# A change to a kernel

A Trainium2 kernel in Tile for eight cores. Each change is traced through the code before it is run; then its result is given, and at the end why.

## The inputs

From the reference program:

~~~python
kernel_name = 'mk_xattn_ffn_d2_seqx_r8_aa58ba'
~~~

The reference program's inputs, by name, type and shape, before any split over the cores:

~~~text
x: bfloat16 [16, 128, 256]
ctx_2048: bfloat16 [16, 128, 256]
mask_Bx1x2048_fk1: bfloat16 [16, 1, 256]
L0_xattn_ssm_kernel: bfloat16 [16, 256]
L0_xattn_D: bfloat16 [16]
L0_ffn_wa: bfloat16 [256, 16]
L0_ffn_rg: bfloat16 [16, 256, 128]
L0_ffn_rgb: bfloat16 [16, 128]
L0_ffn_rw1: bfloat16 [16, 256, 128]
L0_ffn_rb1: bfloat16 [16, 128]
L0_ffn_rw2: bfloat16 [16, 128, 256]
L0_ffn_rb2: bfloat16 [16, 256]
L0_ffn_sg: bfloat16 [2, 256, 128]
L0_ffn_sgb: bfloat16 [2, 128]
L0_ffn_sw1: bfloat16 [2, 256, 128]
L0_ffn_sb1: bfloat16 [2, 128]
L0_ffn_sw2: bfloat16 [2, 128, 256]
L0_ffn_sb2: bfloat16 [2, 256]
L1_xattn_Wq: bfloat16 [128, 128]
L1_xattn_bq: bfloat16 [128]
L1_xattn_Wk: bfloat16 [128, 128]
L1_xattn_bk: bfloat16 [128]
L1_xattn_Wv: bfloat16 [128, 128]
L1_xattn_bv: bfloat16 [128]
L1_ffn_W_fc: bfloat16 [1024, 256]
L1_ffn_W_proj: bfloat16 [256, 1024]
~~~

## The kernel

This version passes the check below. Parts that the changes do not touch are left out, as marked.

~~~python
import concourse.bass as bass
from concourse import mybir
BF = mybir.dt.bfloat16
F32 = mybir.dt.float32
FH = mybir.dt.float16
TSC = 1.0 / 32.0
EUL = 2.718281828459045
ALU = mybir.AluOpType
ACTF = mybir.ActivationFunctionType
AX = mybir.AxisListType
ALLG = [list(range(8))]
NEG = 1.0e6
BIG = 1.0e18
SCL = 8.0 ** -0.5
def input_shard_spec():
    B = ("core_a", "core_b", "hbm")
    return {
        "x": (B, None, None),
        "ctx_2048": (B, None, None),
        "mask_Bx1x2048_fk1": (B, None, None),
        "L1_ffn_W_fc": (B, None),
        "L1_ffn_W_proj": (None, B),
    }
def _ap(ap, dims, off=0):
    return bass.AP(ap.tensor, ap.offset + off, [list(ap.ap[0])] + [list(d) for d in dims])
GENOME = {}
class Bank:
    def __init__(self):
        self.users, self.tile, self.left, self.hold = [], None, 0, {}
    def f32(self, *shape):
        return self._v(self.tile, shape)
    def as_(self, dt, *shape):
        return self._v(self.tile.bitcast(dt), shape)
    def _v(self, ap, shape):
        n = 1
        for d in shape:
            n *= d
        ap = ap[:, 0:n]
        if len(shape) == 1:
            return ap
        names = [f"a{i}" for i in range(len(shape))]
        return ap.rearrange("p (" + " ".join(names) + ") -> p " + " ".join(names), **{n_: d for n_, d in zip(names, shape)})
class Op:
    __slots__ = ("eng", "dur", "fn", "deps", "succ", "alloc", "banks", "prio", "ready", "need", "idx", "lat", "bias", "start", "cls", "name", "mode",
                 "alts", "alt", "lat0")
class Plan:
    CROSS, SAME = 100.0, 127.0
    CAPS = {"x0": 3, "x1": 3, "S": 3, "E": 4, "F": 2}
    def __init__(self):
        self.ops, self.keys, self.bias, self.tag = [], {}, 0.0, {}
        self.all_banks = []
    def add(self, eng, dur, fn, r=(), w=(), a=(), alloc=(), after=(), lat=0.0, cls=None, mode="f", alts=()):
        o = Op()
        o.cls, o.mode, o.name = cls, mode, [k for k in tuple(w) + tuple(a) if isinstance(k, str)]
        o.alts, o.alt, o.alloc, o.idx, o.lat0, o.bias = ((eng, float(dur), fn),) + tuple(alts), 0, tuple(alloc), len(self.ops), lat, self.bias
        deps = set(after)
        for k in r:
            st = self.keys.setdefault(k, [[], [], []])
            deps.update(st[1])
            st[2].append(o)
        for k in a:
            st = self.keys.setdefault(k, [[], [], []])
            deps.update(st[0])
            deps.update(st[2])
            st[1].append(o)
        for k in w:
            st = self.keys.setdefault(k, [[], [], []])
            deps.update(st[1])
            deps.update(st[2])
            self.keys[k] = [[o], [o], []]
        deps.discard(o)
        o.deps, o.succ = sorted(deps, key=lambda d: d.idx), []
        for d in o.deps:
            d.succ.append(o)
        o.banks = tuple(dict.fromkeys(self.tag.get(k, k) for k in tuple(r) + tuple(w) + tuple(a) if isinstance(self.tag.get(k, k), Bank)))
        for b in o.banks:
            if not b.users:
                self.all_banks.append(b)
            b.users.append(o)
        self.ops.append(o)
        return o
    def order(self, nbanks, genome):
        for o in self.ops:
            o.alt = genome[o.idx][1] % len(o.alts) if genome else 0
            o.eng, o.dur, o.fn = o.alts[o.alt]
            o.need, o.ready, o.lat = len(o.deps), 0.0, o.lat0
        for b in self.all_banks:
            b.left, b.hold = len(b.users), {}
        for o in reversed(self.ops):
            o.prio = o.dur + o.lat + max([s_.prio + (self.SAME if s_.eng == o.eng else self.CROSS) for s_ in o.succ], default=0.0)
        for o in self.ops:
            o.prio = 1.0e6 - o.idx if o.eng == "D" else o.prio + o.bias + (genome[o.idx][0] if genome else 0.0)
        free = [(0.0, i) for i in range(nbanks)]
        clock, pend = {}, {}
        for e in "VSGTD":
            clock[e], pend[e] = 0.0, []
        for o in self.ops:
            if o.need == 0:
                pend[o.eng].append(o)
        res, flight, xfer = [], [], 0.0
        bar = next(o for o in self.ops if "scr" in o.name)
        blocked = True
        pmode = "f"
        held = {c: 0 for c in self.CAPS}
        self.occ = [[] for _ in range(nbanks + 1)]
        left = len(self.ops)
        choice = {}
        dirty = set("VSGTD")
        while left:
            best = None
            for e in "VSGTD":
                lst = pend[e]
                if not lst:
                    continue
                if e not in dirty and e != "T":
                    c = choice[e]
                    if c is not None and (best is None or c[0] < best[0]):
                        best = c
                    continue
                cand = []
                ck = clock[e]
                for o in lst:
                    if e == "D" and blocked and o.idx > bar.idx:
                        continue
                    t = ck if ck > o.ready else o.ready
                    for b in o.banks:
                        for e2, te in b.hold.items():
                            if e2 != e and te + self.CROSS > t:
                                t = te + self.CROSS
                    if o.alloc:
                        n = len(o.alloc)
                        if len(free) < n or (o.cls and held[o.cls] + n > self.CAPS[o.cls]):
                            continue
                        t = max(t, free[n - 1][0])
                    cand.append((t, o))
                choice[e] = None
                dirty.discard(e)
                if not cand:
                    continue
                t, o = min(cand, key=lambda c: (c[0], -c[1].prio, c[1].idx))
                while True:
                    near = [c for c in cand if c[1].prio > o.prio and c[0] <= t + 60.0 + (0.6 * o.dur if c[1].prio > o.prio + 2000.0 else 0.0)]
                    if not near:
                        break
                    t, o = max(near, key=lambda c: (c[1].prio, -c[1].idx))
                choice[e] = (t, o)
                if best is None or t < best[0]:
                    best = (t, o)
            assert best is not None, "no operation can run"
            t, o = best
            e = o.eng
            dirty.add(e)
            pend[e].remove(o)
            for b in o.alloc:
                x = free.pop(0)
                b.tile, b.t0, b.cls = x[1], t, o.cls
                if o.cls:
                    held[o.cls] += 1
            if e == "T":
                if o.mode != pmode:
                    o.dur += 109.0
                pmode = o.mode
            end = t + o.dur
            if e == "D":
                xfer = max(t + 1030.0, xfer) + o.dur
                end = t + 379.0
                o.lat = xfer + 1070.0 - end
                flight.append(xfer + 1070.0)
                if len(flight) >= 8:
                    end = max(end, flight[-8])
            clock[e] = end
            o.start = t
            if o is bar:
                blocked = False
            res.append(o)
            left -= 1
            for b in o.banks:
                b.hold[e] = end
                for u in b.users:
                    dirty.add(u.eng)
                b.left -= 1
                if b.left == 0:
                    tf = max([u.start + u.dur for u in b.users]) + self.CROSS
                    if b.tile <= nbanks:
                        free.append((tf, b.tile))
                        free.sort()
                        self.occ[b.tile].append((b.t0, tf))
                    if b.cls:
                        held[b.cls] -= 1
            for s_ in o.succ:
                s_.need -= 1
                s_.ready = max(s_.ready, o.start + 379.0 + o.lat + self.CROSS if e == "D" else 0.0, end + (0.0 if e == "D" else o.lat) + (self.SAME if s_.eng == e else self.CROSS))
                if s_.need == 0:
                    pend[s_.eng].append(s_)
                    dirty.add(s_.eng)
        res.sort(key=lambda o: (o.start, o.idx))
        return res
def kernel(tc, ins, outs):
    nc = tc.nc
    V, S, G, T = nc.vector, nc.scalar, nc.gpsimd, nc.tensor
    ins = {k: v[tuple([slice(None)] * len(v.shape))] for k, v in ins.items()}
    out = outs[0][:, :, :]
    from contextlib import ExitStack
    with ExitStack() as es:
        cp = es.enter_context(tc.tile_pool(name="cp", bufs=1))
        ps = es.enter_context(tc.tile_pool(name="ps", bufs=1, space=bass.MemoryType.PSUM))
        dr = es.enter_context(tc.tile_pool(name="dr", bufs=1, space=bass.MemoryType.DRAM))
        P = Plan()
        NB = 6
        def ct(shape, dt, name):
            return cp.tile(shape, dt, name=name)
        def dve(dur, fn, **k):
            return P.add("V", dur, fn, **k)
        def act(dur, fn, **k):
            return P.add("S", dur, fn, **k)
        def pool(dur, fn, **k):
            return P.add("G", dur, fn, **k)
        def pe(dur, fn, **k):
            return P.add("T", dur, fn, **k)
        def cpy(n, dst, src, half=False, eng="S", **k):
            o = [("S", 50.0 + 0.836 * n, lambda: S.copy(dst(), src())), ("V", (65.0 + 0.52 * n) if half else (65.0 + 1.045 * n), lambda: V.tensor_copy(dst(), src()))]
            if eng == "V":
                o.reverse()
            return P.add(*o[0], alts=o[1:], **k)
        def dma(nbytes, dst, src, w, r=()):
            return P.add("D", max(nbytes / 330.0, 70.0), lambda: nc.sync.dma_start(out=dst, in_=src), w=w, r=r, lat=2000.0)
        def dmas(dst, src, w, nb=8192):
            return dma(nb, dst, src, w)
# ... lines 229 to 232 left out
        scr = dr.tile([16, 384], BF, name="scr")
        cscr = dr.tile([16, 128], BF, name="cscr")
# ... lines 235 to 251 left out
        def load_chunk(kind, st, n):
            nm = f"{kind}{st}"
            g_t = ct([128, n, 2, 128], BF, "wg" + nm)
            u_t = ct([128, n, 2, 128], BF, "wu" + nm)
            d_t = ct([128, n, 256], BF, "wd" + nm)
            for t_, key in ((g_t, "g"), (u_t, "w1")):
                src = ins[f"L0_ffn_{kind}{key}"][st:st + n]
                dma(65536 * n, t_[:].rearrange("p e k f -> p e (k f)"), src.rearrange("e (p k) f -> p e (k f)", k=2), [key + nm])
            dma(65536 * n, d_t[:], ins[f"L0_ffn_{kind}w2"][st:st + n].rearrange("e f d -> f e d"), ["w2" + nm])
            for j in range(n):
                e = st + j + (2 if kind == "r" else 0)
                wmap[e] = (g_t, u_t, d_t, j, nm)
# ... lines 264 to 274 left out
        WA = ct([128, 2, 16], BF, "WA")
# ... lines 276 to 294 left out
        for i in range(8, 16, 4):
            load_chunk("r", i, 4)
        ident = ct([128, 128], BF, "ident")
        identh = ct([128, 128], FH, "identh")
        id32 = ct([128, 128], FH, "id32")
        ones = ct([128, 512], BF, "ones")
        nhalf = ct([128, 1], F32, "nhalf")
        eul = ct([128, 16], F32, "eul")
        sel = ct([128, 16, 128], BF, "sel")
        acc = ps.tile([128, 2, 256], F32, name="acc")
        avt = ps.tile([128, 2, 256], F32, name="avt")
        banks = [ps.tile([128, 512], F32, name=f"bank{i}")[:, :] for i in range(NB)]
# ... lines 307 to 311 left out
        P.bias = 60000.0
        pool(130, lambda: G.memset(ident[:], 0.0), w=["ident"])
        pool(300, lambda: G.affine_select(out=ident[:], in_=ident[:], compare_op=ALU.not_equal, fill=1.0, base=0,
                                          pattern=[[-1, 128]], channel_multiplier=1), w=["ident"])
        dve(102, lambda: V.tensor_copy(identh[:], ident[:]), r=["ident"], w=["identh"])
        dve(102, lambda: V.tensor_scalar(id32[:], ident[:], 1.0 / TSC, None, ALU.mult), r=["ident"], w=["id32"])
        dve(541, lambda: V.memset(ones[:], 1.0), w=["ones"])
        dve(20, lambda: V.memset(nhalf[:], -0.5), w=["nhalf"])
        P.bias = 0.0
# ... lines 321 to 323 left out
        dve(108, lambda: V.memset(e0[0:1, :], 1.0), w=["e0"])
        zt = ct([128, 128], BF, "zt")
        dve(50, lambda: V.memset(zt[:], 0.0), w=["zt"])
        epsl = ct([128, 2], F32, "epsl")
        dve(20, lambda: V.memset(epsl[:, 0:1], 1e-5), w=["epsl"])
# ... lines 329 to 355 left out
        def to_l(src, skeys, dst, dkey, lb, second):
            bk = Bank()
            def f():
                for b in range(2):
                    T.transpose(bk.as_(FH, 2, 128)[:, b, :], src[:, b, lb * 128:(lb + 1) * 128], identh[:])
            pe(220, f, r=list(skeys) + ["identh"], w=[bk], alloc=[bk])
            pv = lambda: bk.as_(FH, 32, 8)
            dv = dst[:, lb, :, :, :].rearrange("p b h i -> p (b h) i")
            cpy(256, lambda: dv[:, :, 0:8], pv, True, r=[bk], w=[dkey + "a"])
            cpy(256, lambda: dv[:, :, 8:16], pv, True, second, r=[bk], w=[dkey + "b"])
# ... lines 366 to 368 left out
                def f(mb=mb, b=b):
                    base = ce[:, mb, b, :, :]
                    in0 = _ap(base, [[16, 16], [0, 8], [1, 8]])
                    in1 = _ap(base, [[16, 16], [1, 8], [1, 8]])
                    V.tensor_tensor(kv[:, mb, :, b, :].rearrange("p h (d i) -> p h d i", d=8), in0, in1, ALU.mult)
# ... lines 374 to 379 left out
        P.bias = 0.0
        pe(263, lambda: T.matmul(acc[:].rearrange("p b l -> p (b l)"), lhsT=ident[:], rhs=xs[:].rearrange("p b l -> p (b l)"),
                                 start=True, stop=False, skip_group_check=True), r=["ident", "xs"], w=["acc0", "acc1"])
        ys = ct([128, 2, 16, 2, 64], FH, "ys")
        for hq in range(4):
            for lb in range(2):
                bk = Bank()
                def f(hq=hq, lb=lb, bk=bk):
                    yp = bk.f32(4, 2, 64)
                    for hh in range(4):
                        h = hq * 4 + hh
                        o = yp[:, hh, :, :]
                        if lb == 0:
                            T.matmul(o, lhsT=Tt[:, h, 0:128], rhs=kv[:, 0, h, :, :], start=True, stop=True)
                        else:
                            T.matmul(o, lhsT=Tt[:, h, 128:256], rhs=kv[:, 0, h, :, :], start=True, stop=False)
                            T.matmul(o, lhsT=Tt[:, h, 0:128], rhs=kv[:, 1, h, :, :], start=False, stop=True)
# ... lines 397 to 407 left out
                    def f(eng=V, b=b, lb=lb, hf=hf):
                        in0 = ys[:, lb, 8 * hf:8 * hf + 8, b, :].rearrange("p h (d j) -> p d h j", d=8)
                        in1 = _ap(qe[:, lb, b, 8 * hf:8 * hf + 8, :], [[1, 8], [16, 8], [1, 8]])
                        eng.tensor_tensor(P1[:, b, lb, :, 8 * hf:8 * hf + 8, :], in0, in1, ALU.mult)
                    dve(335, f, alts=[("G", 1230.0, lambda f=f: f(G))], r=[f"ys{lb}{2 * hf}", f"ys{lb}{2 * hf + 1}", f"qe{lb}a", f"qe{lb}b"], w=[f"P1{b}{lb}{hf}"])
                def f(b=b, lb=lb):
                    for d in range(8):
                        T.matmul(acc[:, b, lb * 128:(lb + 1) * 128], lhsT=P1[:, b, lb, d, :, :].rearrange("p h j -> p (h j)"),
                                 rhs=id32[:], start=False, stop=(lb == 1 and d == 7), skip_group_check=True)
# ... lines 417 to 420 left out
        def f(bkb=bkb):
            for q in range(9):
                T.transpose(bkb.as_(BF, 9, 4)[:, q, :], rows[:, q, :], ident[0:4, 0:4])
        pe(300, f, r=["rowsg0", "rowsg1", "rowsb10", "rowsb11", "ident"], w=[bkb], alloc=[bkb])
        dve(110, lambda bkb=bkb: V.tensor_copy(bc[:], bkb.as_(BF, 9, 4)), r=[bkb], w=["bc"])
        bk = Bank()
        pe(60, lambda bk=bk: T.transpose(bk.as_(BF, 4), mblk[:], ident[0:4, 0:4]), r=["mblk", "ident"], w=[bk], alloc=[bk])
        dve(80, lambda bk=bk: V.tensor_copy(colb[:], bk.as_(BF, 4)), r=[bk], w=["colb"])
        ind = ct([128, 2, 128], BF, "ind")
# ... lines 430 to 443 left out
        def moe_in(b):
# ... lines 445 to 447 left out
            def f():
                for k in range(2):
                    T.transpose(bk.as_(FH, 2, 128)[:, k, :], xn[:, b, :].rearrange("p (d k) -> p k d", k=2)[:, k, :], identh[:])
            pe(220, f, r=[k_("xn"), "identh"], w=[bk], alloc=[bk])
            cpy(256, lambda: xnT[:, b, :, :], lambda: bk.as_(FH, 2, 128), True, r=[bk], w=[k_("xnT")])
            def f():
                for k in range(2):
                    T.matmul(bl.f32(16), lhsT=xnT[:, b, k, :], rhs=WA[:, k, :], start=(k == 0), stop=(k == 1))
            pe(200, f, r=[k_("xnT"), "WA"], w=[bl], alloc=[bl])
            lg, sg = pr[:, b, 1, :], rp[:, b, 0:2]
            dve(81, lambda: V.tensor_copy(lg, bl.f32(16)), r=[bl], w=[k_("lg")])
            dve(85, lambda: V.max(m8[:, b, :], lg), r=[k_("lg")], w=[k_("m8")])
            dve(69, lambda: V.tensor_scalar(sg, m8[:, b, 0:2], -1.0, 85.0, ALU.mult, ALU.min), r=[k_("m8")], w=[k_("sg")])
            pool(664, lambda: G.tensor_tensor(sg, eul[:, 0:2], sg, ALU.pow), r=["eul"], w=[k_("sg")])
# ... lines 462 to 472 left out
            dve(146, lambda: V.scalar_tensor_tensor(cmb[:, b, 2:18], lg, dsum[:, b, 2:3], pr[:, b, 0, :], ALU.add, ALU.mult),
                r=[k_("lg"), k_("w2_"), k_("mk"), "cmbo"], w=[k_("cmb")])
            pe(70, lambda: T.transpose(bm.as_(BF, 128)[0:18, :], cmb[:, b, :], ident[:]), r=[k_("cmb"), "ident"], w=[bm], alloc=[bm])
            dve(131, lambda: V.tensor_copy(cT[0:18, b, :], bm.as_(BF, 128)[0:18, :]), r=[bm], w=[k_("cT")])
            P.bias -= 14000.0
# ... lines 478 to 483 left out
                def f(q=q, bq=bq):
                    for j in range(4):
                        T.matmul(bq.f32(4, 128)[:, j, :], lhsT=sel[:, q * 4 + j, :], rhs=cT[:, b, :], start=True, stop=True)
# ... lines 487 to 500 left out
            def f():
                if b:
                    T.matmul(bk.f32(2, 256)[:, 1, :], lhsT=urow[:, q, :], rhs=ind[:].rearrange("k i t -> k (i t)"), start=True, stop=False,
                             skip_group_check=True)
                for gu, t_ in ((1, u_t), (0, g_t)):
                    for i in range(2):
                        for k in range(2):
                            T.matmul(bk.f32(2, 2, 128)[:, gu, i, :], lhsT=t_[:, j + i, k, :], rhs=xnT[:, b, k, :],
                                     start=(k == 0 and not (b and gu)), stop=(k == 1), skip_group_check=(b == 1))
# ... lines 510 to 547 left out
        def attn_prep():
# ... lines 549 to 553 left out
            def f():
                for i in range(3):
                    T.transpose(bk.as_(BF, 3, 128)[:, i, :], wqkv[:, i, :], ident[:])
            pe(320, f, r=["wqkv0", "wqkv1", "wqkv2", "ident"], w=[bk], alloc=[bk])
            cpy(128, lambda: WvT[:], lambda: bk.as_(BF, 3, 128)[:, 2, :], True, r=[bk], w=["WvT"])
            for p in range(2):
# ... lines 560 to 578 left out
            def f():
                for v in range(4):
                    T.matmul(bv.f32(4)[:, v:v + 1], lhsT=rr(vrow, v), rhs=ones[0:1, 0:1], start=True, stop=True)
            pe(60, f, r=["vrow", "ones"], w=[bv], alloc=[bv])
            dve(70, lambda: V.tensor_copy(vsel[:], bv.f32(4)), r=[bv], w=["vsel"])
            for p in range(2):
                bK = Bank()
                def f(p=p, bK=bK):
                    kps = bK.f32(512)
                    T.matmul(kps, lhsT=rr(WkA, p), rhs=cs[:].rearrange("c b s -> c (b s)"), start=True, stop=False)
                    T.matmul(kps, lhsT=rr(bkA, p), rhs=om[:].rearrange("o b s -> o (b s)"), start=False, stop=True)
# ... lines 590 to 601 left out
            def f():
                vps = bV.f32(4, 128)
                T.matmul(vps, lhsT=e0[:], rhs=brow[:, 2, :].unsqueeze(1).to_broadcast([128, 4, 128]), start=True,
                         stop=False, skip_group_check=True)
                for i in range(4):
                    T.matmul(vps[:, i, :], lhsT=cs[:, i // 2, (i % 2) * 128:(i % 2) * 128 + 128], rhs=WvT[:], start=False,
                             stop=(i == 3), skip_group_check=True)
# ... lines 609 to 624 left out
        def ternary():
            dve(598, lambda: V.tensor_reduce(tsum[:], wt[:], AX.X, ALU.add, apply_absolute_value=True), r=["wt0", "wt1"], w=["tsum"])
            dve(75, lambda: V.tensor_scalar(tsc[:], tsum[:], 1.0 / 64.0, None, ALU.mult), r=["tsum"], w=["tsc"])
            dve(75, lambda: V.tensor_scalar(tsc[:], tsc[:], 1e-8, None, ALU.max), w=["tsc"])
            dve(75, lambda: V.tensor_scalar(tth[:, 0, :], tsc[:], 0.501953125, None, ALU.mult), r=["tsc"], w=["tth0"])
            dve(75, lambda: V.tensor_scalar(tth[:, 1, :], tsc[:], -0.501953125, None, ALU.mult), r=["tsc"], w=["tth1"])
# ... lines 631 to 641 left out
            def f():
                for i in range(4):
                    T.transpose(bk.as_(BF, 4, 128)[:, i, :], tn[:, 2 * i:2 * i + 2, :].rearrange("p a b -> p (a b)"), ident[:])
            pe(430, f, r=["tn", "ident"], w=[bk], alloc=[bk])
            cpy(512, lambda: wsend[:], lambda: bk.as_(BF, 512), True, r=[bk], w=["wsend"])
        def share(after):
            def f():
                with tc.collective(replica_groups=ALLG, shared_outs=[wall[:]], sems=1) as cc:
                    (rv,) = cc.sems
                    cc.remote_dma_broadcast_einops(wall[:], wsend[:], remote_sem=rv, repeat="R p f -> S p R f")
                    cc.wait_inc(rv, 16, acquire=[wall[:]])
            return pool(5000, f, r=["wsend"], w=["wall"], after=after)
# ... lines 654 to 656 left out
        NM = ct([128, 2, 2, 2, 2, 4, 2, 16], BF, "NM")
# ... lines 658 to 662 left out
        for b in range(2):
            for p in range(2):
                pool(455, lambda b=b, p=p: G.memset(NM[:, b, p, :, :, :, :, :], 0.0), w=[f"NMz{b}{p}"])
        def attn_q(b):
            layernorm(acc[:, b, :], f"acc{b}", t3[:, b, :], f"t3{b}", on_act=True)
            cpy(256, lambda: x2[:, b, :], lambda: acc[:, b, :], r=[f"acc{b}"], w=[f"x2{b}"])
            bk = Bank()
            def f():
                for p in range(2):
                    T.matmul(bk.f32(2, 256)[:, p, :], lhsT=rr(WqA, p), rhs=t3[:, b, :], start=True, stop=False)
                    T.matmul(bk.f32(2, 256)[:, p, :], lhsT=rr(bqA, p), rhs=ones[:, 0:256], start=False, stop=True)
            pe(524, f, r=["WqA", "bqA", f"t3{b}", "ones"], w=[bk], alloc=[bk])
            cpy(512, lambda: Qs[:, b, :, :], lambda: bk.f32(2, 256), r=[bk], w=[f"Qs{b}"])
        def attn_max(b, p, v):
            nmk = []
            for w_ in (v, v + 2):
                bks = [Bank(), Bank()]
                def f(w_=w_, bks=bks):
                    for tb in range(2):
                        for hf in range(2):
                            sl = slice(64 * hf, 64 * hf + 64)
                            T.matmul(bks[hf].f32(2, 256)[:, tb, :], lhsT=Qs[sl, b, p, tb * 128:tb * 128 + 128], rhs=Kv[sl, p, w_, b, :],
                                     start=True, stop=True)
                pe(262, f, r=[f"Qs{b}", f"Kv{p}{w_}"], w=bks, alloc=bks, cls="S", mode="r")
                P.bias -= 12000.0
                k = f"NM{b}{p}{w_}"
                nmk.append(k)
                nmk.append(k + "x")
                for hf in range(2):
                    dve(598, lambda w_=w_, hf=hf, bk_=bks[hf]: V.tensor_reduce(
                        NM[:, b, p, v, :, 2 * hf + w_ // 2, v, 8], bk_.f32(2, 256), AX.X, ALU.max, negate=True),
                        r=[bks[hf], f"NMz{b}{p}"], w=[k + ("x" if hf else "")])
                P.bias += 12000.0
            bk = Bank()
            P.bias += 4000.0
            def f():
                q2 = bk.f32(256)
                T.matmul(q2, lhsT=ident[:], rhs=Qs[:, b, p, :], start=True, stop=False, skip_group_check=True)
                for tb in range(2):
                    T.matmul(q2[:, tb * 128:tb * 128 + 128], lhsT=NM[:, b, p, v, tb, :, :, :].rearrange("t g v j -> t (g v j)"), rhs=ident[:],
                             start=False, stop=(tb == 1), skip_group_check=True)
            pe(263, f, r=nmk + ["ident", f"NMz{b}{p}", f"Qs{b}"], w=[bk], alloc=[bk])
            cpy(256, lambda: Qf[:, b, p, v, :], lambda: bk.f32(256), r=[bk], w=[f"Qf{b}{p}{v}"])
            P.bias -= 4000.0
        def attn_start(b):
            pe(263, lambda: T.matmul(avt[:].rearrange("p n t -> p (n t)"), lhsT=e0[:],
                                     rhs=dini[:, b, :, :].rearrange("o n t -> o (n t)"), start=True, stop=False, skip_group_check=True),
               r=["e0", "dini"], w=["av"])
        def attn_exp(b, p, v, after):
            if b == 0 and p == 0:
                pes = Tt[:, 8 * v:8 * v + 8, :].rearrange("p (g s) t -> p g s t", g=4)
            elif b == 0:
                pes = P1[:, v, :, :, :, :].rearrange("p l d h j -> p (l d h j)").bitcast(BF).rearrange("p (g s t) -> p g s t", g=4, s=2)
            elif p == 0:
                pes = kv[:, v, :, :, :].rearrange("p h b i -> p (h b i)").bitcast(BF).rearrange("p (g s t) -> p g s t", g=4, s=2)
            else:
                pes = ys[:, v, :, :, :].rearrange("p h b i -> p (h b i)").bitcast(BF).rearrange("p (g s t) -> p g s t", g=4, s=2)
            for w2 in range(2):
                bks = [Bank(), Bank()]
                w_ = 2 * w2 + v
                def f(w_=w_, bks=bks):
                    for sb in range(2):
                        for hf in range(2):
                            sl = slice(64 * hf, 64 * hf + 64)
                            T.matmul(bks[hf].f32(2, 256)[:, sb, :], lhsT=Kv[sl, p, w_, b, sb * 128:sb * 128 + 128], rhs=Qf[sl, b, p, v, :],
                                     start=True, stop=True)
                pe(262, f, r=[f"Qf{b}{p}{v}", f"Kv{p}{w_}"], w=bks, alloc=bks, after=after, cls="E", mode="r")
                for hf in range(2):
                    g = 2 * hf + w2
                    act(478, lambda g=g, bk=bks[hf], pes=pes: S.activation(pes[:, g, :, :], bk.f32(2, 256), ACTF.Exp, scale=SCL),
                        r=[bks[hf]], w=[f"pe{b}{p}{v}{g}"], after=after)
            r_ = 2 * p + v
            last = (p == 1 and v == 1)
            def f(v=v, pes=pes, r_=r_, last=last):
                for sb in range(2):
                    for n in range(2):
                        for g in range(4):
                            lhsT = Vp[:, 2 * b + sb, g, r_, :] if n == 0 else Op[:, r_, :]
                            T.matmul(avt[32 * g:32 * g + 32, n, :], lhsT=lhsT, rhs=pes[:, g, sb, :],
                                     start=False, stop=last and sb == 1, skip_group_check=True)
            pe(524, f, r=[f"pe{b}{p}{v}{g}" for g in range(4)] + [f"Vp{2 * b}", f"Vp{2 * b + 1}", "Op"], a=["av"], mode="c")
        def attn_out(b):
            ld = ct([128, 256], F32, f"ld{b}")
            le = ct([128, 256], F32, f"le{b}")
            act(264, lambda: S.activation(ld[:], avt[:, 1, :], ACTF.Ln), r=["av"], w=[f"ld{b}"])
            act(264, lambda: S.activation(le[:], ld[:], ACTF.Exp, scale=-1.0), r=[f"ld{b}"], w=[f"le{b}"])
            dve(335, lambda: V.tensor_tensor(le[:], avt[:, 0, :], le[:], ALU.mult), r=["av"], w=[f"le{b}"])
            dve(330, lambda: V.tensor_tensor(x3[:, b, :], le[:], x2[:, b, :], ALU.add), r=[f"le{b}", f"x2{b}"], w=[f"x3{b}"])
        def ffn(b):
            st = ct([128, 6], F32, f"stf{b}")
            mv = ct([128, 2], F32, f"mvf{b}")
            ls = ct([128, 2], F32, f"lsf{b}")
            dve(333, lambda: V.bn_stats(st[:], x3[:, b, :]), r=[f"x3{b}"], w=[f"stf{b}"])
            dve(75, lambda: V.bn_aggr(mv[:], st[:]), r=[f"stf{b}"], w=[f"mvf{b}"])
            act(141, lambda: S.activation(ls[:, 0:1], mv[:, 1:2], ACTF.Ln, bias=epsl[:, 0:1]), r=[f"mvf{b}", "epsl"], w=[f"lsf{b}0"], after=[etab])
            act(141, lambda: S.activation(ls[:, 1:2], ls[:, 0:1], ACTF.Exp, scale=-0.5), r=[f"lsf{b}0"], w=[f"lsf{b}1"])
            dve(323, lambda: V.tensor_scalar(x4n[:, b, :], x3[:, b, :], mv[:, 0:1], ls[:, 1:2], ALU.subtract, ALU.mult),
                r=[f"x3{b}", f"mvf{b}", f"lsf{b}1"], w=[f"x4n{b}"])
            bk = Bank()
            def f():
                for k in range(2):
                    T.transpose(bk.as_(FH, 2, 128)[:, k, :], x4n[:, b, k * 128:(k + 1) * 128], identh[:])
            pe(140, f, r=[f"x4n{b}", "identh"], w=[bk], alloc=[bk])
            xT = ct([128, 2, 128], FH, f"xT{b}")
            cpy(256, lambda: xT[:], lambda: bk.as_(FH, 2, 128), True, r=[bk], w=[f"xT{b}"])
            rl = ct([128, 8, 128], BF, f"rl{b}")
            hh = ct([128, 8, 128], BF, f"hh{b}")
            hs = ct([128, 8, 128], BF, f"hs{b}")
            bs, bo = Bank(), Bank()
            for qt in range(4):
                bz = Bank()
                sl = slice(qt * 2, qt * 2 + 2)
                kk = f"{b}{qt}"
                def f(qt=qt, bz=bz):
                    for j in range(2):
                        hb = qt * 2 + j
                        for k in range(2):
                            T.matmul(bz.f32(2, 128)[:, j, :], lhsT=wall[:, hb, k * 128:(k + 1) * 128], rhs=xT[:, k, :],
                                     start=(k == 0), stop=(k == 1))
                pe(264, f, r=["wall", f"xT{b}"], w=[bz], alloc=[bz], cls="F")
                sq1 = lambda eng, sl=sl: eng.tensor_tensor(hh[:, sl, :], rl[:, sl, :], rl[:, sl, :], ALU.mult)
                sq = lambda eng, sl=sl: eng.tensor_tensor(hs[:, sl, :], hh[:, sl, :], hh[:, sl, :], ALU.mult)
                rf = [("S", 264.0, lambda sl=sl, bz=bz: S.activation(rl[:, sl, :], bz.f32(2, 128), ACTF.Relu)),
                      ("V", 333.0, lambda sl=sl, bz=bz: V.tensor_scalar(rl[:, sl, :], bz.f32(2, 128), 0.0, None, ALU.max))]
                if b and qt % 2:
                    rf.reverse()
                P.add(*rf[0], alts=rf[1:], r=[bz], w=["rl" + kk])
                for src_, dst_, nm_ in ((rl, hh, "hh"), (hh, hs, "hs")):
                    sqs = [("G", 625.0, lambda sl=sl, a_=src_, d_=dst_: G.tensor_tensor(d_[:, sl, :], a_[:, sl, :], a_[:, sl, :], ALU.mult)),
                           ("V", 200.0, lambda sl=sl, a_=src_, d_=dst_: V.tensor_tensor(d_[:, sl, :], a_[:, sl, :], a_[:, sl, :], ALU.mult)),
                           ("S", 307.0, lambda sl=sl, a_=src_, d_=dst_: S.activation(d_[:, sl, :], a_[:, sl, :], ACTF.Square))]
                    k0 = 0 if b == 0 else (1 if nm_ == "hh" else 2)
                    sqs = [sqs[k0]] + [x for i_, x in enumerate(sqs) if i_ != k0]
                    P.add(*sqs[0], alts=sqs[1:], r=[("rl" if nm_ == "hh" else "hh") + kk], w=[nm_ + kk])
            def f():
                for hb in range(8):
                    T.matmul(bs.f32(1), lhsT=hs[:, hb, :], rhs=ones[:, 0:1], start=(hb == 0), stop=(hb == 7))
            pe(250, f, r=[f"hs{b}{i}" for i in range(4)] + ["ones"], w=[bs], alloc=[bs])
            for i in range(2):
                def f(i=i):
                    for hb in range(4 * i, 4 * i + 4):
                        T.matmul(bo.f32(256), lhsT=hh[:, hb, :], rhs=wall[:, hb, 256:512], start=(hb == 0), stop=(hb == 7))
                pe(524, f, r=[f"hh{b}{2 * i}", f"hh{b}{2 * i + 1}", "wall"], w=[bo], alloc=[bo] if i == 0 else [])
            rs = ct([128, 2], F32, f"rsf{b}")
            act(119, lambda: S.activation(rs[:, 0:1], bs.f32(1), ACTF.Ln, bias=epsl[:, 1:2], scale=1.0 / 1024.0), r=[bs, "epsl"], w=[f"rsf{b}"])
            act(119, lambda: S.activation(rs[:, 1:2], rs[:, 0:1], ACTF.Exp, scale=-0.5), w=[f"rsf{b}"])
            dve(396, lambda: V.scalar_tensor_tensor(fin[:, b, :], bo.f32(256), rs[:, 1:2], x3[:, b, :], ALU.mult, ALU.add),
                r=[bo, f"rsf{b}", f"x3{b}"], w=[f"fin{b}"])
            def f():
                with tc.collective(replica_groups=ALLG, shared_outs=[ev[:, b, :, :]], sems=1) as cc:
                    (rv,) = cc.sems
                    cc.remote_dma_broadcast_einops(ev[:, b, :, :], fin[:, b, :], remote_sem=rv, repeat="R p f -> S p R f")
                    cc.wait_inc(rv, 16, acquire=[ev[:, b, :, :]])
            pool(3500, f, r=[f"fin{b}"], w=[f"ev{b}"])
            dma(524288, out.rearrange("(r b) s l -> b s r l", b=2)[b], ev[:, b, :, :], ["out"], [f"ev{b}"])
        P.bias = 30000.0
        moe_in(0)
        P.bias = 20000.0
        moe_in(1)
        for b in range(2):
            for q in range(9):
                P.bias = 8000.0 - 10.0 * q - 4000.0 * b
                expert_pair(b, q)
        P.bias = 10000.0
        attn_prep()
        P.bias = -25000.0
        ternary()
        P.bias = 20000.0
        attn_q(0)
        attn_q(1)
        pw1 = P.keys["rst31"][0]
        etab = act(1283, lambda: S.preload_act_table_set("natural_log_exp_and_others"), w=["table"], after=gelus)
        units = [(b, p, v) for b in range(2) for p in range(2) for v in range(2)]
        for i, u in enumerate(units):
            P.bias = 12000.0 - 100.0 * i
            attn_max(*u)
        share(pw1)
        for i, u in enumerate(units):
            b, p, v = u
            if p == 0 and v == 0:
                P.bias = 0.0
                attn_start(b)
            P.bias = 6000.0 - 100.0 * i
            attn_exp(*u, [etab])
            if p == 1 and v == 1:
                P.bias = 6000.0
                attn_out(b)
                P.bias = 0.0 if b else 7000.0
                ffn(b)
        seq = P.order(NB, [GENOME.get(o.idx, (0.0, 0)) for o in P.ops])
        find = lambda nm: next(o for o in seq if nm in o.name)
        fin_ = lambda o: o.start + o.dur
        holds = {b: [(o.start - 150.0, fin_(o) + 150.0) for o in seq if b in o.banks and o.eng != "T"] for b in (accb, avb)}
        wins = [(fin_(find("xn1")) + 200.0, find("stt31").start - 300.0, acc[:, 1, :], holds[accb])]
        avs = [o for o in seq if "av" in o.name]
        rd = [find("ld0").start, find("ld1").start]
        st0 = [o for o in avs if o.mode == "f"]
        for b in range(2):
            wins.append((fin_(st0[b]) + 10.0, rd[b] - 800.0, avt[:, 0, :], holds[avb]))
        fill = []
        at_ = 500.0
        def target(t0, t1):
            for i, oc in enumerate(P.occ):
                if all(t1 < x0 or t0 > x1 for x0, x1 in oc):
                    return banks[i], 512, True
            for x0, x1, ap, hold in wins:
                if t0 > x0 and t1 < x1 and all(t1 < y0 or t0 > y1 for y0, y1 in hold):
                    return ap, 256, False
            return None, 0, False
        mode_ = "f"
        for o in [o for o in seq if o.eng == "T"]:
            while o.start - at_ > (120.0 if o.mode == "f" == mode_ else 400.0):
                mode_ = "f"
                ap, n, st = target(at_, at_ + 300.0)
                if o.start - at_ < (320.0 if at_ > 4500.0 else 500.0):
                    n = min(n, 128)
                d = max(n, 64) / (1.95 if at_ > 4500.0 else 1.2)
                if ap is not None:
                    fill.append((at_, n, ap, st))
                at_ += d
            at_, mode_ = max(at_, fin_(o)), o.mode
        fill.reverse()
        with tc.manual_schedule():
            for o in seq:
                while fill and fill[-1][0] <= o.start:
                    _, n, ap, st = fill.pop()
                    T.matmul(ap[:, 0:n], lhsT=(ident if st else zt)[:], rhs=ones[:, 0:n], start=st, stop=st, skip_group_check=not st)
                for b in o.alloc:
                    b.tile = banks[b.tile]
                o.fn()
~~~

## The check

Each version is built for the chip and then run in the instruction-level simulator with its race detector on. The run must end, and the outputs must be finite and agree with the reference within bounds. A version can fail by a data race, a semaphore race, a deadlock, NaN or inf, wrong values, a read of memory that it has not written, or a refusal by the build. The simulator fills memory that was never written with NaN and refuses most reads of bytes that still belong to an earlier tile. Tile gives a tile its slot at its first write; tiles of one tag take their slots in the order in which the code first writes them, while other ready work may be reordered; a deadlock over slots is found when the kernel is built.

## Change 1, to the kernel above

~~~diff
--- before.py
+++ after.py
@@ -23,7 +23,88 @@
     }
 def _ap(ap, dims, off=0):
     return bass.AP(ap.tensor, ap.offset + off, [list(ap.ap[0])] + [list(d) for d in dims])
-GENOME = {}
+GENOME = {0: (141602, 0), 1: (-5389, 0), 2: (132948, 0), 3: (-14501, 0), 4: (78870, 0), 5: (-77449, 0), 6: (-222556, 0), 7: (-77138, 0), 8:
+          (-116272, 0), 9: (-208318, 0), 10: (108445, 0), 11: (113174, 0), 12: (118649, 0), 13: (89224, 0), 14: (78645, 0), 15: (87536, 0),
+          16: (27586, 0), 17: (-2442, 0), 18: (37200, 0), 19: (-78479, 0), 20: (73777, 0), 21: (35759, 0), 22: (-12332, 0), 23: (30274, 0),
+          24: (13657, 0), 25: (102680, 0), 26: (-29633, 0), 27: (-35087, 0), 28: (-26890, 0), 29: (-98140, 0), 30: (-104393, 0), 31:
+          (-100270, 0), 32: (-42896, 0), 33: (41764, 0), 34: (-55359, 0), 35: (-66841, 0), 36: (-94176, 0), 37: (-46427, 0), 38: (-88901,
+          0), 39: (-174215, 0), 40: (29607, 0), 41: (61593, 0), 42: (-33062, 0), 43: (-202438, 0), 44: (-203283, 0), 45: (10075, 0), 46:
+          (-4279, 0), 47: (-96032, 0), 48: (111162, 0), 49: (-20806, 0), 50: (42516, 0), 51: (-70919, 0), 52: (-151927, 0), 53: (103935, 0),
+          54: (-204511, 0), 55: (155429, 0), 56: (119977, 0), 57: (-9844, 0), 58: (-78735, 0), 59: (23111, 0), 60: (160159, 0), 61: (53565,
+          0), 62: (259486, 0), 63: (50112, 0), 64: (123401, 0), 65: (51538, 0), 66: (74435, 1), 67: (-126917, 0), 68: (-80247, 0), 69:
+          (-35907, 0), 70: (-129115, 0), 71: (-41185, 1), 72: (-125609, 0), 73: (-79150, 0), 74: (-15795, 0), 75: (200, 0), 76: (56380, 0),
+          77: (-11583, 0), 78: (44412, 0), 79: (50309, 0), 80: (37928, 0), 81: (12021, 0), 82: (92958, 0), 83: (68102, 0), 84: (-7809, 0),
+          85: (-92531, 0), 86: (60661, 0), 87: (6498, 0), 88: (-6114, 0), 89: (65090, 0), 90: (97095, 0), 91: (-81351, 0), 92: (-33659, 0),
+          93: (-48030, 0), 94: (-35964, 0), 95: (-77028, 0), 96: (-34183, 0), 97: (-30835, 0), 98: (31970, 0), 99: (-70270, 0), 100: (65962,
+          0), 101: (-19235, 0), 102: (44030, 0), 103: (-21911, 0), 104: (17495, 0), 105: (19582, 0), 106: (16390, 0), 107: (14194, 1), 108:
+          (-10247, 0), 109: (-87872, 0), 110: (59772, 0), 111: (59340, 0), 112: (17613, 0), 113: (12947, 0), 114: (-29930, 1), 115: (-68888,
+          0), 116: (67565, 0), 117: (-11351, 0), 118: (-122280, 0), 119: (-33772, 0), 120: (48162, 0), 121: (-31036, 0), 122: (-210952, 0),
+          123: (-7157, 0), 124: (-129970, 0), 125: (24662, 0), 126: (-34865, 0), 127: (-1405, 0), 128: (-107310, 0), 129: (-50950, 0), 130:
+          (-16698, 0), 131: (38206, 0), 132: (74461, 0), 133: (82068, 0), 134: (54203, 0), 135: (-16331, 0), 136: (50995, 0), 137: (111150,
+          0), 138: (153231, 0), 139: (117572, 0), 140: (163592, 0), 141: (204401, 0), 142: (185032, 0), 143: (157352, 0), 144: (70142, 0),
+          145: (27234, 0), 146: (27873, 0), 147: (89277, 0), 148: (38410, 0), 149: (18709, 0), 150: (32835, 0), 151: (22621, 0), 152:
+          (65547, 0), 153: (86580, 0), 154: (65849, 0), 155: (39511, 0), 156: (126389, 0), 157: (70626, 0), 158: (95006, 0), 159: (2925, 0),
+          160: (7923, 0), 161: (16065, 0), 162: (22120, 0), 163: (-12159, 0), 164: (-6449, 0), 165: (-1527, 0), 166: (-29645, 0), 167:
+          (2809, 0), 168: (39125, 0), 169: (137083, 0), 170: (231030, 0), 171: (105569, 0), 172: (46226, 0), 173: (-3442, 0), 174: (63293,
+          0), 175: (6673, 0), 176: (1622, 0), 177: (-7563, 0), 178: (12868, 0), 179: (94737, 0), 180: (44394, 0), 181: (56636, 0), 182:
+          (93990, 0), 183: (-12373, 0), 184: (108720, 0), 185: (3475, 0), 186: (7314, 0), 187: (47334, 0), 188: (673, 0), 189: (39003, 0),
+          190: (3265, 0), 191: (-1204, 0), 192: (-10949, 0), 193: (1512, 0), 194: (-2603, 0), 195: (-32450, 0), 196: (7645, 0), 197: (22384,
+          0), 198: (53918, 0), 199: (-95028, 0), 200: (26696, 0), 201: (35919, 0), 202: (5833, 0), 203: (-41469, 0), 204: (2138, 0), 205:
+          (1567, 0), 206: (50439, 0), 207: (30455, 0), 208: (2064, 0), 209: (2834, 0), 210: (2205, 0), 211: (2166, 0), 212: (3000, 0), 213:
+          (3134, 0), 214: (3254, 0), 215: (33822, 0), 216: (3916, 0), 217: (10864, 0), 218: (2926, 0), 219: (4744, 0), 220: (-2810, 0), 221:
+          (-2605, 0), 222: (3542, 0), 223: (19696, 0), 224: (22749, 0), 225: (27014, 0), 226: (34115, 0), 227: (-38069, 0), 228: (20184, 0),
+          229: (20800, 0), 230: (16615, 0), 231: (17812, 0), 232: (3395, 0), 233: (68839, 0), 234: (1626, 0), 235: (-62085, 0), 236: (98,
+          0), 237: (-1535, 0), 238: (4342, 0), 239: (50342, 0), 240: (20121, 0), 241: (-1876, 0), 242: (-39, 0), 243: (-14309, 0), 244:
+          (10798, 0), 245: (28777, 0), 246: (17480, 0), 247: (57037, 0), 248: (42448, 0), 249: (7770, 0), 250: (27694, 0), 251: (14862, 0),
+          252: (9511, 0), 253: (10883, 0), 254: (-1481, 0), 255: (6614, 0), 256: (-13249, 0), 257: (-11514, 0), 258: (-4721, 0), 259:
+          (-54240, 0), 260: (3531, 0), 261: (13034, 0), 262: (450, 0), 263: (3640, 0), 264: (61881, 0), 265: (28531, 0), 266: (396, 0), 267:
+          (8462, 0), 268: (-534, 0), 269: (-17204, 0), 270: (-26920, 0), 271: (20558, 0), 272: (-99851, 0), 273: (5556, 0), 274: (41207, 0),
+          275: (2748, 0), 276: (-8029, 0), 277: (1685, 0), 278: (-17806, 0), 279: (-29238, 0), 280: (-11694, 0), 281: (32345, 0), 282:
+          (-481, 0), 283: (-7169, 0), 284: (-25435, 0), 285: (-1262, 0), 286: (-69503, 0), 287: (25814, 0), 288: (-48, 0), 289: (9322, 0),
+          290: (1287, 0), 291: (52095, 0), 292: (2768, 0), 293: (-44357, 0), 294: (-9812, 0), 295: (18922, 0), 296: (561, 0), 297: (33948,
+          0), 298: (4975, 0), 299: (12245, 0), 300: (-67094, 0), 301: (209, 0), 302: (-1478, 0), 303: (1536, 0), 304: (-30753, 0), 305:
+          (-23409, 0), 306: (4759, 0), 307: (71611, 0), 308: (-2222, 0), 309: (-5390, 0), 310: (-59, 0), 311: (73981, 0), 312: (56569, 0),
+          313: (58221, 0), 314: (-10393, 0), 315: (-100, 0), 316: (2874, 0), 317: (803, 0), 318: (8654, 0), 319: (50070, 0), 320: (4436, 0),
+          321: (-18330, 0), 322: (-4075, 0), 323: (-15485, 0), 324: (9169, 0), 325: (-92589, 0), 326: (21331, 0), 327: (-2032, 0), 328:
+          (-71423, 0), 329: (-105153, 1), 330: (-41771, 0), 331: (-41964, 0), 332: (8090, 0), 333: (-53795, 0), 334: (-57977, 0), 335:
+          (-33200, 0), 336: (94730, 0), 337: (33839, 0), 338: (-45201, 0), 339: (-134640, 0), 340: (2288, 0), 341: (37002, 0), 342: (27008,
+          0), 343: (100798, 0), 344: (91015, 0), 345: (-5628, 0), 346: (-9274, 0), 347: (-115834, 0), 348: (-7340, 0), 349: (27571, 0), 350:
+          (-114866, 0), 351: (51714, 0), 352: (-105417, 0), 353: (21267, 0), 354: (-26441, 0), 355: (2073, 0), 356: (3444, 0), 357: (-2967,
+          0), 358: (157, 0), 359: (4329, 0), 360: (-5315, 1), 361: (-267, 0), 362: (151864, 0), 363: (3915, 0), 364: (24959, 0), 365: (7340,
+          0), 366: (26580, 0), 367: (-12267, 0), 368: (-48008, 0), 369: (-37582, 0), 370: (-111857, 1), 371: (-142345, 1), 372: (-124562,
+          0), 373: (-40985, 0), 374: (-216307, 0), 375: (-47400, 0), 376: (-184079, 0), 377: (-161610, 0), 378: (14602, 0), 379: (-72677,
+          0), 380: (17733, 0), 381: (-99446, 0), 382: (15622, 0), 383: (11049, 0), 384: (-19840, 0), 385: (-3386, 0), 386: (-11411, 0), 387:
+          (-12375, 0), 388: (29278, 0), 389: (42998, 0), 390: (63609, 0), 391: (60290, 0), 392: (6004, 0), 393: (-19290, 0), 394: (20541,
+          0), 395: (-63953, 0), 396: (169938, 0), 397: (11706, 0), 398: (-21846, 0), 399: (-77105, 0), 400: (-133482, 0), 401: (82968, 0),
+          402: (-16049, 0), 403: (-114220, 0), 404: (21490, 0), 405: (45721, 0), 406: (91047, 0), 407: (144579, 0), 408: (138597, 1), 409:
+          (60375, 0), 410: (120288, 0), 411: (69757, 0), 412: (77002, 0), 413: (145699, 0), 414: (35552, 0), 415: (-6378, 0), 416: (-19780,
+          0), 417: (-33431, 0), 418: (118506, 0), 419: (1014, 0), 420: (-2513, 0), 421: (-3606, 0), 422: (-1655, 0), 423: (-4358, 0), 424:
+          (-7900, 0), 425: (66770, 0), 426: (99821, 0), 427: (38378, 0), 428: (2947, 0), 429: (3920, 0), 430: (29404, 0), 431: (7763, 0),
+          432: (27871, 0), 433: (9765, 0), 434: (-15055, 0), 435: (2735, 0), 436: (2312, 0), 437: (2914, 0), 438: (20177, 0), 439: (107, 0),
+          440: (154, 0), 441: (2194, 0), 442: (66103, 0), 443: (-6208, 0), 444: (-35207, 0), 445: (-11701, 0), 446: (-14086, 0), 447:
+          (-12074, 0), 448: (-50517, 0), 449: (9067, 0), 450: (16159, 0), 451: (24881, 0), 452: (5883, 0), 453: (5392, 0), 454: (15754, 0),
+          455: (9612, 0), 456: (38317, 0), 457: (28371, 0), 458: (45031, 0), 459: (8550, 0), 460: (5805, 0), 461: (1221, 0), 462: (3178, 0),
+          463: (15701, 0), 464: (60520, 0), 465: (109256, 0), 466: (72063, 0), 467: (928, 0), 468: (-23937, 0), 469: (-1571, 0), 470: (-300,
+          0), 471: (-12096, 0), 472: (3444, 0), 473: (2684, 0), 474: (14082, 0), 475: (35103, 0), 476: (34537, 0), 477: (11073, 0), 478:
+          (75554, 0), 479: (48598, 0), 480: (21779, 0), 481: (-7728, 0), 482: (-18533, 0), 483: (-8539, 0), 484: (-35341, 0), 485: (-40909,
+          0), 486: (-33319, 0), 487: (-25432, 0), 488: (-29199, 0), 489: (-45285, 0), 490: (-42444, 0), 491: (31084, 0), 492: (-1264, 0),
+          493: (-11963, 0), 494: (-20, 0), 495: (16082, 0), 496: (-514, 0), 497: (3463, 0), 498: (-1151, 0), 499: (2851, 0), 500: (127648,
+          0), 501: (7620, 0), 502: (20391, 0), 503: (-114429, 0), 504: (25130, 0), 505: (-55439, 0), 506: (15067, 0), 507: (47620, 0), 508:
+          (63774, 0), 509: (73804, 0), 510: (71043, 0), 511: (125181, 0), 512: (8260, 0), 513: (8140, 0), 514: (72824, 0), 515: (75321, 0),
+          516: (-3794, 0), 517: (26160, 0), 518: (625, 0), 519: (2068, 0), 520: (-26114, 0), 521: (-58313, 0), 522: (1876, 0), 523: (28688,
+          1), 524: (-92128, 0), 525: (36282, 1), 526: (-63490, 2), 527: (-129262, 0), 528: (-137506, 0), 529: (-26924, 0), 530: (-102524,
+          1), 531: (-113575, 2), 532: (-83652, 0), 533: (-127873, 1), 534: (-26797, 0), 535: (-141794, 1), 536: (-121575, 0), 537: (-14797,
+          1), 538: (-39337, 0), 539: (-201429, 1), 540: (-116640, 0), 541: (-149634, 0), 542: (-21699, 0), 543: (-172049, 0), 544: (-153087,
+          0), 545: (-185397, 0), 546: (-163270, 0), 547: (-213191, 0), 548: (-260008, 0), 549: (-165948, 0), 550: (-151790, 0), 551:
+          (-151985, 0), 552: (-102724, 0), 553: (-105043, 0), 554: (-54509, 0), 555: (-48847, 0), 556: (14556, 0), 557: (2240, 0), 558:
+          (-26623, 0), 559: (-33479, 0), 560: (-10179, 0), 561: (2495, 0), 562: (-41820, 0), 563: (-7444, 0), 564: (-42570, 0), 565: (10119,
+          0), 566: (-32599, 0), 567: (-93007, 0), 568: (-28427, 0), 569: (-41303, 0), 570: (-45176, 0), 571: (-28472, 0), 572: (-36337, 0),
+          573: (-9722, 0), 574: (18729, 0), 575: (25212, 0), 576: (23012, 0), 577: (29733, 0), 578: (90605, 0), 579: (58837, 0), 580:
+          (60784, 0), 581: (141368, 0), 582: (110745, 0), 583: (650, 0), 584: (-47033, 0), 585: (-77421, 0), 586: (-37478, 0), 587:
+          (-106533, 1), 588: (-27942, 0), 589: (59616, 0), 590: (-40477, 0), 591: (-151058, 2), 592: (16685, 0), 593: (8472, 1), 594:
+          (-12716, 0), 595: (-58980, 2), 596: (62349, 0), 597: (93657, 0), 598: (131416, 0), 599: (-62139, 0), 600: (-36160, 0), 601:
+          (49432, 1), 602: (63951, 0), 603: (113574, 0), 604: (193973, 0), 605: (171987, 0), 606: (62884, 0), 607: (93225, 0), 608: (94420,
+          0), 609: (179198, 0), 610: (128696, 0), 611: (115035, 0)}
 class Bank:
     def __init__(self):
         self.users, self.tile, self.left, self.hold = [], None, 0, {}
@@ -860,7 +941,7 @@
         for b in range(2):
             wins.append((fin_(st0[b]) + 10.0, rd[b] - 800.0, avt[:, 0, :], holds[avb]))
         fill = []
-        at_ = 500.0
+        at_ = max([500.0] + [fin_(o) + 50.0 for o in seq if set(o.name) & {"ones", "ident", "zt"}])
         def target(t0, t1):
             for i, oc in enumerate(P.occ):
                 if all(t1 < x0 or t0 > x1 for x0, x1 in oc):
~~~

### Trace

1. The diff has two hunks.
   - Hunk 1 turns `GENOME = {}` into a table from operation index to (priority offset, alternative index). It touches no buffer directly, only the engine choice and emission order computed by `Plan.order`, and so which of the `banks` each `Bank` gets.
   - Hunk 2 replaces `at_ = 500.0` by a maximum over the planned finish times of writers of `ones`, `ident` and `zt`. It touches only which filler matmuls exist. No tile, shape, pool tag or explicit semaphore changes.

2. How the table enters: `[GENOME.get(o.idx, (0.0, 0)) for o in P.ops]` already gave `order` a non-empty list before. Now `o.alt = genome[o.idx][1] % len(o.alts)` may be nonzero and `o.prio` gets up to about ±260000 added. The modulo keeps the index in range.

3. Does the table belong to this operation list? The tail can be counted. One `ffn` adds 7 ops (stats, aggr, Ln, Exp, normalise, transpose, copy), 4×4 in the loop, 3 matmul ops, then rs twice, fin, collective and DMA: 31. One `b` of attention adds 1 + 4×7 + 4 = 33. The last key is 611, so `ffn(1)` would be 581..611, b=1 attention 548..580 and `ffn(0)` 517..547.
   Checks: 587 is `(…, 1)`, the `cpy` of xT1; 591 and 595 are 2, the third-choice `hs` squares; 593 and 601 are 1, relu for qt 1 and 3. In `ffn(0)`, 523 is the copy, 525 relu, 526 the `hh` square with 2. Every nonzero value in these ranges falls on an op with that many alternatives, so the indices match this kernel.

4. Are the chosen alternatives legal? `cpy` swaps ScalarE copy and VectorE `tensor_copy`, both able to read PSUM. The relu choice is S or V on `bz`, again PSUM-capable. The GpSimd choices are the squares over `rl`, `hh`, `hs` and the product over `ys`, `qe`, `P1`, all `cp` tiles in SBUF. The Trainium skill's PSUM page bars GpSimd from PSUM; no printed GpSimd alternative names a bank. In `alts=[("G", 1230.0, lambda f=f: f(G))]` the first parameter of `f` is `eng`, so the call binds correctly. Alternatives in left-out lines cannot be examined.

5. Can an offset move an op before its producer? In `order` an op enters `pend` only when `s_.need == 0`, after all deps were placed. Its time is at least `end + SAME` or `end + CROSS`, hence later than the producer's start, and `res.sort(key=lambda o: (o.start, o.idx))` keeps producers first. For DMA, ready is `o.start + 379.0 + o.lat + self.CROSS`, later too. Priority picks only among ready ops. The order is therefore a topological order of the declared keys, and Tile emits waits from actual accesses in that order.

6. Which aliases escape the keys? `attn_exp` writes `pes` over Tt, P1, kv and ys under the names `pe…`. What keeps the old readers earlier? The exps carry `after=[etab]`, and `etab` has `after=gelus`. The printed expert matmuls read `xnT`, which comes from `xn` and so from `acc` after the P1 matmuls. Those consume P1, made from ys, made from Tt and kv. The gelu list itself is in a left-out part; with both halves in it, every old reader is an ancestor whatever the priorities. The views differ between b (Tt, P1 for 0; kv, ys for 1) and between v, so no two units share bytes.

7. NM: the zeroing writes `NMz{b}{p}`; the max reads that key, and the folding matmul reads `nmk` plus `NMz`. It reads only slice `NM[:, b, p, v, …]`, whose entries come from its own v. The `w_` loop covers v and v+2, both in `nmk`. No order allowed by the keys leaves a hole.

8. Accumulation order. `a=["av"]` ops depend on the opener but not on each other, so the op with `last` may now run before another unit. Does an early `stop=True` harm it? Later matmuls are `start=False`; per the Trainium skill's PSUM page `last_mm` has no effect, and set bits mean add. `ld` reads key "av", hence waits for all accumulators. `acc` with `stop=(lb == 1 and d == 7)` behaves alike and has `skip_group_check=True`.

9. Banks. Could the new order run out, meeting `assert best is not None, "no operation can run"`? Holders such as `bo` (taken at the first half, freed after `fin`) need later `bz` banks. S ops take two under cap 3, E two under cap 4, F at most 2. A dead end cannot be excluded by a local bound, and hand simulation of 612 ops is impossible. However, `order` is deterministic, and step 3 shows the table was made against exactly this list. A table that hits the assert would have no schedule at all. This stays a small residual.

10. Row-mode ops write `bks[hf]`, one bank per row half, so two row tiles never share a bank at once; bank reassignment does not change that. A bank is returned only when `b.left == 0`, after its reader was placed.

11. Hunk 2. Fillers read `ident` or `zt` and `ones`. With offsets, the early memsets may start later than 500: would a filler read unwritten SBUF? The new start is `fin_(o) + 50.0` over every op whose `name` meets the set. `name` holds string write keys, so both `ident` pool ops, the `ones` memset and the `zt` memset count. A filler at `at_` is emitted before the first op with `start >= at_`; each memset has a smaller start, so it is already emitted. This guard closes the hazard hunk 1 could open.

12. Filler targets under the new order: free banks use `P.occ`, rebuilt per `order`, with `start=True`, and only outside `[t0, tf]`; `tf` exceeds every user's start, so no live bank is overwritten in emission order. Accumulator windows begin after `xn1` and after `st0[b]`; `zt` is zero and `start=False`, so zero is added to written data. `st0` stays in b order because b=1's `w=["av"]` depends on earlier readers. If a window inverts under the new times, the test `t0 > x0 and t1 < x1` simply fails.

13. Collectives: `share` writes `wall`, read by `ffn`; each `ev{b}` has its own region and its own `sems=1`. The same table runs on all eight cores, so their order is identical everywhere. No left wait is removed.

14. Weighing: the riskiest new access is the filler's read of `ones`, `ident` and `zt`, closed by the new `at_` line. What remains is an undeclared alias in attn_prep, expert_pair, layernorm, moe_in or ternary, or a bank dead end; no printed line shows either. The expectation is a pass.

Verdict before the run: it passes the check (chance of passing: 86 in 100).

### Result

The version passed the check.

## Why change 1 passed

A near version read memory that it had not written, or went out of bounds:

~~~text
concourse.bass_interp.WorkerFailure: Worker process crashed during simulation: 1 (exit code 1), 2 (exit code 1), 3 (exit code 1), 4 (exit code 1), 5 (exit code 1), 6 (exit code 1), 7 (exit code 1), 8 (exit code 1)
Worker 1 raised RuntimeError: Attempt to read data for sbuf tensor ones_137 (id: 39) accessed memory that's uninitialized
(The other workers' errors are in this exception's `raised`, and on stderr.)
~~~

From that version to this one:

~~~diff
--- before.py
+++ after.py
@@ -942,5 +942,5 @@
             wins.append((fin_(st0[b]) + 10.0, rd[b] - 800.0, avt[:, 0, :], holds[avb]))
         fill = []
-        at_ = 500.0
+        at_ = max([500.0] + [fin_(o) + 50.0 for o in seq if set(o.name) & {"ones", "ident", "zt"}])
         def target(t0, t1):
             for i, oc in enumerate(P.occ):
~~~

The table adds offsets to `o.prio`, so the operations run in a different order. Real operations stay safe. `order` admits one only when `s_.need == 0`, and `s_.ready` lies after each producer's end, so sorting by start keeps declared producers first.

The filler matmuls carry no such dependency. They are inserted by time alone, by `while fill and fill[-1][0] <= o.start`, and read `ident` or `zt` together with `ones`. A filler emitted before the memset of `ones` has no earlier writer to wait for, so Tile has nothing to order it behind.

The near version kept `at_ = 500.0`, and its run stopped with "sbuf tensor ones_137 … accessed memory that's uninitialized". The message does not name the reader. It is a filler: only the `at_` line differs between the two versions, `at_` decides only which fillers are made and when, and the planned operations and their order are the same in both.

The new line starts `at_` at least 50.0 after the planned finish of every operation whose `name` holds `ones`, `ident` or `zt`. Each such writer therefore starts earlier than any filler and is emitted first. The rule comes from the code and the message.

In the kernel before the change, 500.0 sufficed for its own order. The bias `P.bias = 60000.0` on `ident` and `ones` likely helped (no run isolates it).

On a chip. No chip run of this version is shown, and a pass in the simulator leaves that open.

The trace in hindsight. Step 11 decided it: it named the unwritten read by fillers and the `at_` line that closes it, and the near version's message bears this out.

Step 2 is false in "`o.prio` gets up to about ±260000 added" for DMA operations: for engine "D" the value is `1.0e6 - o.idx`, with no table offset.

Recounted, step 3 holds: 31 operations per `ffn`, 33 per attention half, ranges 517..547, 548..580 and 581..611.

A guess: "made against exactly this list" in step 9. Step 6 rests on left-out lines for `gelus` and the making of `xn`.

The pass settles the bank dead-end doubt of step 9 and, for the simulator, the alias doubt of step 14.

To carry over. When a change reorders a planned schedule, check every instruction inserted by time outside the dependency graph: each operand's writer must be emitted before the first insertion, under the new order rather than a constant that suited the old one.
